# A change to a kernel

A Trainium2 kernel in raw Bass. Each change is traced through the code before it is run; then its result is given, and at the end why.

## The inputs

From the reference program:

~~~python
kernel_name = 'mk_gnn_preln_d4_gnn_r32_57c94d'
~~~

The reference program's inputs, by name, type and shape:

~~~text
x: float32 [3125, 64]
src: int32 [50000]
dst: int32 [50000]
edge_attr_16: float32 [50000, 16]
edge_attr_3: float32 [50000, 3]
edge_weight: float32 [50000]
L0_gnn_We: float32 [16, 64]
L0_gnn_be: float32 [64]
L0_gnn_W1: float32 [64, 64]
L0_gnn_b1: float32 [64]
L0_gnn_W2: float32 [64, 64]
L0_gnn_b2: float32 [64]
L2_gnn_W_node: float32 [3, 64, 64]
L2_gnn_W_e1: float32 [3, 3, 64]
L2_gnn_b_e1: float32 [3, 64]
L2_gnn_W_e2: float32 [3, 64, 64]
L2_gnn_b_e2: float32 [3, 64]
L2_gnn_Wa1: float32 [3, 131, 64]
L2_gnn_ba1: float32 [3, 64]
L2_gnn_Wa2: float32 [3, 64, 1]
L2_gnn_ba2: float32 [3, 1]
L2_gnn_bias: float32 [3, 64]
L2_gnn_ln_g: float32 [3, 64]
L2_gnn_ln_b: float32 [3, 64]
L3_gnn_W: float32 [64, 128]
L3_gnn_bn_gamma: float32 [64]
L3_gnn_bn_beta: float32 [64]
L3_gnn_bn_mean: float32 [64]
L3_gnn_bn_var: float32 [64]
~~~

## The kernel

This version passes the check below. Parts that the changes do not touch are left out, as marked.

~~~python
from contextlib import ExitStack
import concourse.bass as bass
from concourse import mybir
F32 = mybir.dt.float32
BF16 = mybir.dt.bfloat16
F16 = mybir.dt.float16
I16 = mybir.dt.int16
I32 = mybir.dt.int32
ALU = mybir.AluOpType
ACT = mybir.ActivationFunctionType
AX_X = mybir.AxisListType.X
N, E, D = 3125, 50000, 64
LO, HI = 125, 25
EP, EJ = 125, 400
DA, DB = 16, 3
T = 416
K = 4
U = 8
CH = 4
UC = U // CH
CT = K * UC
BODY = K * U
NB = T // BODY
assert NB * BODY == T and T >= E // 128 + HI
R = 4
# ... lines 26 to 28 left out
C = 24
# ... lines 30 to 34 left out
CB = 4
CG = -(-HI // CB)
CW = CB * LO
BINS = HI * CG
PER2 = 11
PER_U = (5, 6)
PER_BODY = PER2 * U // 2
STEPS_D = NB * PER_BODY
TABLE_W = 576
assert STEPS_D >= T - 1 + BINS - HI and STEPS_D <= TABLE_W and HI - (CG - 1) * CB == 1
EV = 2
EO = 4
DB0 = 6
# ... lines 48 to 50 left out
assert NR + NG * GB == HI
# ... lines 52 to 56 left out
assert sum(CHUNKS) == GC and GR * CHUNKS[0] == 2 * SG and CR * GR == 2 * 2 * SG
JR = 8
EP_L0, EP_L2, EP_L3 = 0, 1, 1 + LAYERS
AB, AP, MW = 7, 68, 96
assert (AB - 1) * AP + MW <= 512 and 4 * AB >= HI and AP > D
# ... lines 62 to 64 left out
def gnn_kernel(nc, x, src, dst, edge_attr_16, edge_attr_3, edge_weight,
# ... lines 66 to 68 left out
    with ExitStack() as ctx:
# ... lines 70 to 73 left out
        rows_dst = nc.dram_tensor("rows_dst", [128 * T, C], F32).ap()
        rows_src = nc.dram_tensor("rows_src", [128 * T, C2], F32).ap()
        dense = nc.dram_tensor("dense", [CG, 128, HI, CW], F32).ap()
# ... lines 77 to 80 left out
        steps_of = nc.dram_tensor("steps_of", [3, BINS + 1], F32).ap()
        starts = nc.dram_tensor("starts", [2, HI], F32).ap()
        iota_row = sb("iota_row", [128, 128])
        iota_row_b = sb("iota_row_b", [128, 128], BF16)
        iota_col_h = sb("iota_col_h", [128, CW], F16)
        iota_p = sb("iota_p", [128, 1])
        ident = sb("ident", [128, 128])
# ... lines 88 to 91 left out
        zeros = sb("zeros", [128, CW])
        zeros_b = sb("zeros_b", [128, 512], BF16)
        acc_at = sb("acc_at", [1, 2, T], I32)
        tab_at = sb("tab_at", [1, 2, T], I32)
# ... lines 96 to 98 left out
        stage = sb("stage", [EP, 2, SG, C])
# ... lines 100 to 113 left out
        assert spare_at + 4 * 128 <= 5 * HI * D
# ... lines 115 to 121 left out
        wl0 = sb("wl0", [K * C, K, D])
# ... lines 123 to 126 left out
        wz = sb("wz", [K * C, K, D])
        wt = sb("wt", [K * C, K // 2, 2 * D])
# ... lines 129 to 149 left out
        def carve(shape, dt=F32):
# ... lines 151 to 154 left out
            assert used[0] + w <= WORDS, (used[0], w)
            a = arena[0:shape[0], used[0]:used[0] + w]
            used[0] += w
            if dt != F32:
                a = a.bitcast(dt)[:, 0:n]
            if len(shape) > 2:
                names = "abcd"[:len(shape) - 1]
                a = a.rearrange(f"p ({' '.join(names)}) -> p {' '.join(names)}",
                                **{x: d for x, d in zip(names, shape[1:])})
            return a
# ... lines 165 to 170 stand in the diff
        key_of = carve([1, TABLE_W], I32)
        bin_end = carve([1, BINS], I32)
        used[0] = WORDS - HI * (CG * CB)
        deg_parts = carve([128, HI, CG * CB])
        used[0] = 0
        key = carve([EP, 2, EJ])
        lo = carve([EP, 2, EJ])
        hi = carve([EP, 2, EJ])
        ta = carve([EP, 2, EJ])
# ... lines 180 to 184 left out
        iota_t = carve([128, TABLE_W])
        bin_col = carve([128, 10])
        start_col = carve([128, 2])
        bin_end_f = carve([1, BINS])
        tables_from = used[0]
        begun = carve([128, 2, TABLE_W])
        bin_of = carve([1, TABLE_W])
        turn_of = carve([1, TABLE_W])
        used[0] = tables_from
        earlier = carve([128, HI, GC + 1])
# ... lines 195 to 224 left out
        fill = carve([128, T // 8, C])
        fill2 = carve([128, T // 4, C2])
        at16 = carve([EP, EJ, DA])
        dst_one = carve([EP, 2, GC, GP], BF16)
        assert used[0] <= KEEP_FROM, (used[0], KEEP_FROM)
        used[0] = 0
        pay = carve([128, CH, CT, C])
        pay2 = carve([128, CH, CT, C2])
        rows = carve([128, U, K, 2 * D])
        oh = carve([128, R, K, 128])
        payT = carve([K * C, R, 128])
        s1 = carve([128, R, 2, K, D])
        msg = carve([128, R, K, MW])
        dense_from = used[0]
        all_rows = carve([128, T, C])
        rows_to = used[0]
        used[0] = dense_from
        lhs = carve([128, PER2, 3, 128], BF16)
        rhs = carve([128, PER2, CW], BF16)
        ev = carve([128, EO, CW])
        assert used[0] <= rows_to
        used[0] = rows_to
        lo_col = carve([128, T])
        src_blk = carve([128, T])
        src_all = carve([128, T])
        w_parts = carve([128, T, 3], BF16)
        rel_key = carve([128, CG, T])
        assert used[0] <= KEEP_FROM
# ... lines 253 to 261 left out
        assert used[0] <= (CG - 1) * NR * CW + HI * LO
        used[0] = 0
        kept = carve([128, CG - 1, NR, CW])
        kept_last = carve([128, HI, LO])
        slots_from = used[0]
        slots = carve([128, NG, GB, CW])
        oT = carve([128, 2, CW])
# ... lines 269 to 272 left out
        ps = ctx.enter_context(nc.psum_tensor("ps", [128, 8, 512], F32))
        flat = ps[:].rearrange("p b c -> p (b c)")
        TURN_AT = 6 * 512
        def projected(q, width):
            return flat[0:LO, q % 2 * 1536:q % 2 * 1536 + PB * 256].rearrange("p (k c) -> p k c", k=PB)[:, :, 0:width]
        def mlp_out(i):
            return ps[0:LO, 2 + i % 2 * 3, 0:PB * D].rearrange("p (k d) -> p k d", k=PB)
        FB = HI // AB
        acc_full = ps[0:LO, 0:FB, 0:AB * AP].rearrange("p g (b c) -> p g b c", b=AB)
        acc_rest = ps[0:LO, FB, 0:(HI - FB * AB) * AP].rearrange("p (b c) -> p b c", c=AP)
        def in_full(a):
# ... lines 284 to 290 stand in the diff
        def payT_ps(bank):
            return ps[0:K * C, bank, 0:128]
        hid_ps = ps[:, 7, 0:256].rearrange("p (q e) -> p q e", q=K // 2)
        ohT_ps = ps[:, 6, 128:128 + K * 64].bitcast(BF16).rearrange("p (k e) -> p k e", k=K)
        loaded = sem("loaded")
        consts = sem("consts")
        dve_consts = sem("dve_consts")
        filled = sem("filled")
        dve_step = sem("dve_step")
        keys_ready = sem("keys_ready")
        keys_turned = sem("keys_turned")
        keys_copied = sem("keys_copied")
# ... lines 303 to 321 left out
        gathered = [sem(f"gathered{u}") for u in range(U)]
# ... lines 323 to 326 left out
        tr_ready = sem("tr_ready")
        payT_ready = sem("payT_ready")
        lin_ready = sem("lin_ready")
        sum_ready = sem("sum_ready")
        msg_ready = sem("msg_ready")
# ... lines 332 to 374 left out
        op_ready = sem("op_ready")
        built = sem("built")
        bank_free = sem("bank_free")
# ... lines 378 to 388 left out
        loads = [(xs[:], x.rearrange("(p h) d -> p h d", p=LO)),
                 (w1s[:], W1), (w2s[:], W2), (b1c[:], b1.unsqueeze(1)),
                 (b2r[:], b2.partition_broadcast(LO)), (w3s[:], W3),
                 (bnc[:, 0:1], bn_gamma.unsqueeze(1)), (bnc[:, 1:2], bn_var.unsqueeze(1))]
# ... lines 393 to 395 left out
        for k in range(K):
            block_loads += [(wl0[C * k:C * k + DA, k, :], We), (wl0[C * k + C_ONE:C * k + C_ONE + 1, k, :], be.unsqueeze(0))]
        def layer_loads(l):
# ... lines 399 to 403 left out
            for k in range(K):
                q, f = k // 2, (k % 2) * D
                r, o = C * k + C_ATT3, C * k + C_ONE
                a += [(wz[r:r + DB, k, :], Wa1[l, 2 * D:2 * D + DB]), (wz[o:o + 1, k, :], ba1[l].unsqueeze(0)),
                      (wt[r:r + DB, q, f:f + D], W_e1[l]), (wt[o:o + 1, q, f:f + D], b_e1[l].unsqueeze(0))]
# ... lines 409 to 412 left out
                    (lnbr[:], ln_b[l].partition_broadcast(LO))]
        def hold(eng, semaphore, value):
            eng.wait_ge(semaphore, value)
            eng.sem_inc(held, 1)
        def load_values(eng, at_, lowest, highest):
            _, values = nc.values_load_multi_w_load_instructions(
                at_, engines=(eng.engine,), min_val=lowest, max_val=highest, skip_runtime_bounds_check_because=
                "the tables are worked out from counts of edges, and every entry is within its bounds by construction")
            return values
# ... lines 422 to 427 stand in the diff
            with ops.Fori(1, NB - 1) as i:
                for u in range(U):
                    turn(i, u, 2, True)
            for u in range(U):
                turn(NB - 1, u, 2, u + 1 < U)
        def of(array, v):
            return array[:, v % R]
        block = ctx.enter_context(nc.Block())
        @block.sync
        def _(sp):
# ... lines 438 to 461 left out
            for i in range(8):
                n = T // 8
# ... lines 464 to 473 left out
            for i in range(4):
                n = T // 4
# ... lines 476 to 480 left out
            for x in range(3):
                sp.dma_start(steps_of[x, 1:BINS + 1].rearrange("(d g) -> d g", d=HI), step_of_bin[:, x, :]).then_inc(starts_out, 16)
            for x in range(3):
                sp.dma_start(steps_of[x:x + 1, 0:1], zero).then_inc(starts_out, 16)
            sp.dma_start(starts[0].unsqueeze(1), d_start[0:HI, :]).then_inc(starts_out, 16)
            sp.dma_start(starts[1].unsqueeze(0), start_of[0:1, :]).then_inc(starts_out, 16)
            sp.wait_ge(starts_out, 16 * 8)
            for h, (b0, n) in enumerate(((0, LO), (LO, BINS - LO))):
                for x, first in enumerate((1, 1, 1, 0, 0)):
                    sp.dma_start(bin_col[0:n, 2 * x + h:2 * x + h + 1],
                                 steps_of[(0, 1, 2, 1, 2)[x], first + b0:first + b0 + n].unsqueeze(1)).then_inc(starts_in, 16)
            for x in range(2):
                sp.dma_start(start_col[0:HI, x:x + 1], starts[x].unsqueeze(1)).then_inc(starts_in, 16)
            sp.dma_start(bin_end_f[:, 0:BINS - 1], steps_of[0:1, 2:BINS + 1]).then_inc(starts_in, 16)
# ... lines 495 to 504 left out
            def stream(ep, frm, to):
                view = frm.rearrange("(p t) c -> p t c", p=128)
                with sp.Fori(0, NB) as i:
                    m = ep * NB + i
                    for c in range(CH):
                        sp.wait_ge(slots_free, m * U + (c + 1) * UC)
                        sp.dma_start(to[:, c, :, :], view[:, bass.ds(i * BODY + c * CT, CT), :]).then_inc(pay_in[c], 16)
# ... lines 512 to 517 left out
            quarter = T // 4
# ... lines 519 to 521 left out
            stream(EP_L0, rows_dst, pay)
            sp.wait_ge(acc_done, 1)
            for g in range(EO):
                sp.wait_ge(ev_out[g], 16 * (1 + len(range(g, BINS, EO))))
# ... lines 526 to 529 left out
            with sp.Fori(0, STEPS) as s:
                with sp.Fori(0, CG - 1) as c:
                    for g in range(NG):
                        sp.wait_ge(slot_used, (s * (CG - 1) + c) * NG + (g + 1))
                        sp.dma_start(slots[:, g], dense[bass.ds(c, 1), :, NR + g * GB:NR + (g + 1) * GB, :].rearrange(
                            "o p b w -> (o p) b w")).then_inc(slot_in[g], 16)
            with sp.Fori(0, LAYERS) as l:
# ... lines 537 to 543 left out
                stream(l + EP_L2, rows_dst, pay)
# ... lines 545 to 552 left out
        def _(pool):
            nc.gpsimd.iota(iota_row[:], [[1, 128]], base=0, channel_multiplier=0, allow_small_or_imprecise_dtypes=True)
            nc.gpsimd.iota(iota_p[:], [[0, 1]], base=0, channel_multiplier=1, allow_small_or_imprecise_dtypes=True)
            nc.gpsimd.iota(iota_t, [[1, TABLE_W]], base=0, channel_multiplier=0, allow_small_or_imprecise_dtypes=True)
# ... lines 557 to 564 left out
            pool.sem_inc(consts, 1)
            nc.gpsimd.memset(stage[:, :, :, 0:C_ONE], 0.0)
            nc.gpsimd.memset(stage[:, :, :, C_ONE:C_ONE + 1], 1.0)
            nc.gpsimd.memset(stage[:, :, :, C_ONE + 1:C], 0.0)
            nc.gpsimd.memset(wl0[:], 0.0)
# ... lines 570 to 576 left out
            nc.gpsimd.memset(fill[:, :, C_KEY + 1:C], 0.0)
# ... lines 578 to 580 left out
            pool.sem_inc(consts, 1)
            def scatter(n, to, copies, places, width, other=None):
                def prepare(i, h, wait):
                    js = bass.ds((i * 2 + h) * SG, SG)
                    if wait:
                        hold(pool, scattered[h], (i + n * G2) * (16 * SG))
                    for lo_c, hi_c, part in copies:
                        if hi_c is None and lo_c == other:
                            nc.gpsimd.tensor_copy(stage[:, h, :, lo_c].bitcast(I32), part[:, js])
                        elif hi_c is None:
                            nc.gpsimd.tensor_copy(stage[:, h, :, lo_c], part[:, js])
                        else:
                            nc.gpsimd.tensor_copy(stage[:, h, :, lo_c:hi_c], part[:, js, 0:hi_c - lo_c])
                    nc.gpsimd.tensor_copy(stage_at[:, h, :], places[:, js]).then_inc(staged, 1)
                def send(h, columns):
                    for j in columns:
                        nc.gpsimd.indirect_dma_start(
                            to, bass.IndirectOffsetOnAxis(ap=stage_at[:, h, j:j + 1], axis=0),
# ... lines 599 to 622 left out
            def gather(ep, p, c_other, frm, width):
                hold(pool, table_in, 32 * (NP * ep + 1))
                with pool.Fori(0, NB) as i:
                    m = ep * NB + i
                    for c in range(CH):
                        pool.wait_ge(pay_in[c], 16 * (m + 1))
                        hold(pool, slots_free, m * U + (c + 1) * UC)
                        for u in range(c * U // CH, (c + 1) * U // CH):
                            for k in range(K):
                                j = (u * K + k) % CT
                                nc.gpsimd.indirect_dma_start(
                                    rows[:, u, k, 0:width], None, frm,
                                    bass.IndirectOffsetOnAxis(ap=p[:, c, j, c_other:c_other + 1].bitcast(I32), axis=0)).then_inc(gathered[u], 16)
# ... lines 636 to 646 left out
        def _(v):
# ... lines 648 to 675 left out
            v.sem_inc(proj_read, 1)
            v.sem_inc(layer_w_free, 1)
            v.sem_inc(turned_read, 1)
# ... lines 679 to 687 left out
            v.sem_inc(dve_consts, 1)
# ... lines 689 to 694 left out
            v.sem_inc(lo_ready, 1)
            nc.vector.tensor_copy(hib, hi)
            link(nc.vector.scalar_tensor_tensor(pair, hi[:, 1, :], float(HI), hi[:, 0, :], ALU.mult, ALU.add))
            v.sem_inc(keys_ready, 1)
# ... lines 699 to 734 left out
            link(nc.vector.tensor_tensor_scan(flat_earlier, ones_b[:, 0:1].to_broadcast([128, HI * (GC + 1)]), flat_earlier, 0.0,
# ... lines 736 to 744 left out
            v.sem_inc(here_ready, 1)
# ... lines 746 to 754 left out
            def look_up(m):
# ... lines 756 to 762 left out
                nc.vector.tensor_tensor(looked[:, m % 2, :, 0:n], earlier[:, :, r0:r0 + n],
                                        base[:, m // NC_, :].unsqueeze(2).to_broadcast([128, HI, n]), ALU.add).then_inc(looked_ready, 1)
            def place(order, to):
                look_up(order * NC_)
                for c in range(NC_):
# ... lines 768 to 789 left out
                    nc.vector.scalar_tensor_tensor(to[:, js], pos_c, float(T), tq, ALU.mult, ALU.add).then_inc(placed, 1)
# ... lines 791 to 834 left out
            link(nc.vector.scalar_tensor_tensor(step_of_bin[:, 2, :], iota_row[0:HI, 0:CG], float(T), step_of_bin[:, 1, :], ALU.mult, ALU.add))
            v.sem_inc(starts_made, 1)
            v.wait_ge(starts_in, 16 * 13)
            link(nc.vector.tensor_tensor(bin_col[:, 2:6], bin_col[:, 2:6], bin_col[:, 6:10], ALU.subtract))
            for h, n in enumerate((LO, BINS - LO)):
# ... lines 840 to 843 left out
            def step_sums(x):
                return ps[0:1, 2 * x:2 * x + 2, 0:TABLE_W // 2]
            link(nc.vector.tensor_scalar(bin_of.rearrange(two, b=2), step_sums(0), -1.0, None, ALU.add))
            link(nc.vector.tensor_scalar(turn_of, bin_of, 1.0 / EV, -(0.5 - 0.5 / EV), ALU.mult, ALU.add))
            link(nc.vector.tensor_scalar(turn_of, turn_of, ROUND, None, ALU.add))
            link(nc.vector.tensor_scalar(turn_of, turn_of, -ROUND, None, ALU.add))
            link(nc.vector.scalar_tensor_tensor(turn_of, turn_of, -float(EV), bin_of, ALU.mult, ALU.add))
            link(nc.vector.tensor_scalar(bank_of, turn_of, 512.0, float(DB0 * 512), ALU.mult, ALU.add))
            link(nc.vector.tensor_scalar(need, bin_of, 1.0, None, ALU.add))
            for x, to, most in ((1, tile_of, T - 1), (2, key_of, CG * T - 1)):
                link(nc.vector.tensor_tensor(turn_of.rearrange(two, b=2), step_sums(x), iota_t[0:1, :].rearrange(two, b=2), ALU.add))
                link(nc.vector.tensor_scalar(to, turn_of, float(most), None, ALU.min))
            for x in range(2):
                ins = nc.vector.tensor_scalar(begun[0:HI, x, 0:T], iota_t[0:HI, 0:T], start_col[0:HI, x:x + 1], None, ALU.is_ge)
            ins.then_inc(starts_ready, 1)
            v.wait_ge(starts_summed, 2)
            for side, bank in ((1, 5), (0, 6)):
                block_of, bank_no = bin_of[:, 0:T], turn_of[:, 0:T]
                link(nc.vector.tensor_scalar(block_of, ps[0:1, bank, 0:T], -1.0, None, ALU.add))
# ... lines 863 to 867 left out
            link(nc.vector.tensor_scalar(bin_end[:, 0:BINS - 1], bin_end_f[:, 0:BINS - 1], float(PER2), None, ALU.add))
            link(nc.vector.memset(bin_end[:, BINS - 1:BINS], STEPS_D + PER2))
            v.sem_inc(blk_ready, 1)
            src_bits = all_rows[:, :, C_OTHER].bitcast(I32)
            v.wait_ge(all_in, 16 * 4)
            nc.vector.tensor_copy(w_parts[:, :, 0], all_rows[:, :, C_W])
            link(nc.vector.tensor_copy(src_all, src_bits))
            link(nc.vector.tensor_scalar(lo_col, src_all, 1.0 / HI, -0.48, ALU.mult, ALU.add))
            link(nc.vector.tensor_scalar(lo_col, lo_col, ROUND, None, ALU.add))
            link(nc.vector.tensor_scalar(lo_col, lo_col, -ROUND, None, ALU.add))
            link(nc.vector.scalar_tensor_tensor(src_blk, lo_col, -float(HI), src_all, ALU.mult, ALU.add))
            link(nc.vector.scalar_tensor_tensor(src_blk, src_blk, float(LO), all_rows[:, :, C_KEY], ALU.mult, ALU.add))
            for g in range(CG):
                nc.vector.tensor_scalar(rel_key[:, g, :], src_blk, float(-g * CW), None, ALU.add)
            w_rest = all_rows[:, :, C_W]
            for part in range(1, 3):
# ... lines 884 to 903 stand in the diff
                if v_ % UC == 0:
                    v.wait_ge(pay_in[c], 16 * (m + (v_ // U + 1)))
                v.wait_ge(slots_free, m * U + (v_ + U - R + 1))
                j0 = v_ * K % CT
                if weights:
                    nc.vector.tensor_copy(of(msg, v_)[:, :, D], p[:, c, j0:j0 + K, C_W])
                for k in range(K):
                    key_at = p[:, c, j0 + k, c_key:c_key + 1]
                    if turned:
                        nc.vector.tensor_scalar(of(ohb, v_)[:, k, :], iota_row_b[:], key_at, None, ALU.is_equal)
                    ins = nc.vector.tensor_scalar(of(oh, v_)[:, k, :], iota_row_b[:], key_at, None, ALU.is_equal)
# ... lines 915 to 917 left out
            def add_local_rows(m, v_, n1, edge):
                v.wait_ge(lin_ready, m * U + (v_ + 1))
                v.wait_ge(gathered[v_ % U], 16 * K * (m + 1))
                to, at_ = (1, D) if edge else (0, 0)
                sums = by_two(of(s1, v_)[:, to])
                nc.vector.tensor_tensor(sums, local_ps[:, :, :, 0], by_two(rows[:, v_ % U, :, at_:at_ + D]), ALU.add).then_inc(add_a, 1)
                if edge:
                    nc.vector.tensor_tensor(by_two(of(s1, v_)[:, 0]), edge_ps, by_two(rows[:, v_ % U, :, 0:D]), ALU.add)
                v.wait_ge(add_a, n1 + 1)
                nc.vector.tensor_tensor(sums, sums, local_ps[:, :, :, 1], ALU.add).then_inc(add_b, 1)
                v.wait_ge(add_b, n1 + 1)
                nc.vector.tensor_tensor(sums, sums, local_ps[:, :, :, 2], ALU.add).then_inc(sum_ready, 1)
            v.wait_ge(pay_in[0], 16)
            link(nc.vector.memset(msg, 0.0))
            def turn_keys(i, v_):
# ... lines 933 to 952 stand in the diff
            nc.vector.tensor_copy(deg[:, 1, 0:FB * AB].rearrange("p (g b) -> p g b", g=FB), acc_full[:, :, :, D])
            nc.vector.tensor_copy(deg[:, 1, FB * AB:HI], acc_rest[:, :, D])
            nc.vector.tensor_tensor(in_full(hs), in_full(hs), acc_full[:, :, :, 0:D], ALU.add)
            nc.vector.tensor_tensor(in_rest(hs), in_rest(hs), acc_rest[:, :, 0:D], ALU.add).then_inc(acc_read, 1)
            v.wait_ge(acc_read, 1)
            v.sem_inc(hs_ready, 1)
            link(nc.vector.tensor_scalar(deg[:], deg[:], 1.0, None, ALU.add))
            def take_turned(i):
                v.wait_ge(stT_done, i + 1)
                if i >= 2:
                    v.wait_ge(mlp_done, i - 1)
                tp = flat[0:D, TURN_AT:TURN_AT + PB * 128].rearrange("p (k c) -> p k c", k=PB)
# ... lines 965 to 967 left out
            for i in range(NP):
                v.wait_ge(proj_done, i + 2)
                bl = slice(i * PB, (i + 1) * PB)
                nc.vector.tensor_tensor(t1[:, bl, :], mlp_out(i), b2r[:].unsqueeze(1).to_broadcast([LO, PB, D]),
# ... lines 972 to 976 left out
            v.sem_inc(layer1_start, 1)
            link(nc.vector.tensor_scalar(inv_deg[:], deg[:], 1e-30, None, ALU.max))
            v.sem_inc(sqrt_in, 1)
# ... lines 980 to 987 left out
            v.sem_inc(h_ready, CG)
# ... lines 989 to 991 left out
            def next_h(n, first, count, h, h_next):
                bl = bass.ds(first, count)
# ... lines 994 to 999 left out
                nc.vector.tensor_tensor(t1[:, bl, :], t2[:, bl, :], keep[:, bl].unsqueeze(2).to_broadcast([LO, count, D]),
# ... lines 1001 to 1012 left out
            link(nc.vector.memset(msg, 0.0))
# ... lines 1014 to 1016 left out
            with v.Fori(0, LAYERS) as l:
# ... lines 1018 to 1024 left out
                lk(nc.vector.tensor_copy(floor[:], floors[:, bass.ds(l, 1)]))
                v.sem_inc(hs_ready, 1)
                hold(v, table_in, 32 * (NP * l + 1))
                for i in range(NP):
# ... lines 1029 to 1031 left out
                    nc.vector.tensor_tensor(tab2[:, bl, 0:D], y[:, :, 0:D], be2r[:].unsqueeze(1).to_broadcast([LO, PB, D]), ALU.add)
# ... lines 1033 to 1035 left out
                v.sem_inc(node_ready, 1)
# ... lines 1037 to 1041 left out
                v.sem_inc(local_ready, 1)
                def message(m, v_, n1):
                    v.wait_ge(att_ready, n1 + 1)
                    nc.vector.tensor_tensor(of(msg, v_)[:, :, 0:D], of(s1, v_)[:, 0], of(att, v_).unsqueeze(2).to_broadcast([128, K, D]),
                                            ALU.mult).then_inc(msg_ready, 1)
                def turn2(i, u, before, more):
                    m = (l + EP_L2) * NB + i
                    n1 = (l * NB + i) * U + u
                    if before == 0:
                        one_hots(m, u, pay, C_KEY, False, True)
                    if more:
                        one_hots(m, u + 1, pay, C_KEY, False, True)
                    add_local_rows(m, u, n1, True)
                    v.wait_ge(sum_ready, m * U + (u + 1))
                    nc.vector.scalar_tensor_tensor(of(zr, u), of(s1, u)[:, 1], 0.0, wa2r[:].unsqueeze(1).to_broadcast([128, K, D]),
                                                   ALU.max, ALU.mult).then_inc(zr_ready, 1)
                    if before:
                        message(m, u - 1, (l * NB + i) * U + (u - 1))
                    v.wait_ge(zr_ready, n1 + 1)
                    nc.vector.tensor_reduce(of(logit, u), of(zr, u), AX_X, ALU.add).then_inc(logit_ready, 1)
                over_units(v, turn2)
                message((l + EP_L2) * NB + (NB - 1), U - 1, l * (NB * U) + (NB * U - 1))
                hold(v, norm_w, 16 * 3 * (l + 1))
                v.wait_ge(acc_done, l + EP_L2 + 1)
                nc.vector.tensor_tensor(in_full(t1), acc_full[:, :, :, 0:D],
                                        biasr[:].unsqueeze(1).unsqueeze(1).to_broadcast([LO, FB, AB, D]), ALU.add)
                nc.vector.tensor_tensor(in_rest(t1), acc_rest[:, :, 0:D],
                                        biasr[:].unsqueeze(1).to_broadcast([LO, HI - FB * AB, D]), ALU.add).then_inc(acc_read, 1)
# ... lines 1070 to 1074 left out
                v.sem_inc(layer_w_free, 1)
                assert ln[0] == COUNT, ln[0]
# ... lines 1077 to 1080 left out
            v.sem_inc(hs_ready, 1)
            for i in range(NP):
# ... lines 1083 to 1085 left out
                nc.vector.tensor_tensor(t2[:, bl, :], y[:, :, 0:D], bnr[:, 1, :].unsqueeze(1).to_broadcast([LO, PB, D]), ALU.add)
                nc.vector.tensor_copy(t1[:, bl, :], y[:, :, D:2 * D]).then_inc(proj_read, 1)
            v.wait_ge(proj_read, (LAYERS + 2) * NP + 1)
            v.sem_inc(node_ready, 1)
# ... lines 1090 to 1094 left out
            v.sem_inc(local_ready, 1)
            def turn3(i, u, before, more):
                m = i + EP_L3 * NB
                if before == 0:
# ... lines 1099 to 1101 left out
                add_local_rows(m, u, (i + LAYERS * NB) * U + u, False)
# ... lines 1103 to 1107 left out
        def _(a):
# ... lines 1109 to 1111 left out
            a.sem_inc(slot_used, NG)
            for g in range(EO):
                a.sem_inc(ev_out[g], 16)
# ... lines 1115 to 1124 left out
            nc.scalar.copy(dst_f[:], key[:, 1, :]).then_inc(made_rows, 1)
# ... lines 1126 to 1145 left out
            def evict(d, c, at_col, q, g, end):
                blocks = CB if g < CG - 1 else 1
                slot, bank = q % EO, DB0 + q % EV
                b = d * CG + g
                a.wait_ge(ev_out[slot], c * (16 * CB * CG // EO) + 16 * (q // EO + 1))
                hold(a, built, end)
                for r in range(blocks):
                    ins = nc.scalar.activation(ev[:, slot, r * LO:(r + 1) * LO], ps[:, bank, r * LO:(r + 1) * LO], ACT.Copy,
                                               accum_out=deg_parts[:, bass.ds(d, 1), g * CB + r])
                ins.then_inc(ev_ready, 1)
                a.wait_ge(ev_ready, b + 1)
                nc.scalar.copy(ps[:, bank, 0:blocks * LO], zeros[:, 0:blocks * LO]).then_inc(bank_free, 1)
                to = dense[bass.ds(c, 1), :, g * CB:g * CB + blocks, at_col:at_col + LO].rearrange("o p b w -> (o p) b w")
                a.dma_start(to, ev[:, slot, 0:blocks * LO].rearrange("p (b w) -> p b w", b=blocks)).then_inc(ev_out[slot], 16)
            def ends_of(d):
                return load_counts(a, bin_end[0:1, bass.ds(d * CG, CG)], PER2 + 1, PER2 + STEPS_D)
# ... lines 1162 to 1170 left out
            def payload(m, v_, bank):
                a.wait_ge(slots_free, m * U + (v_ + U - R + 1))
                a.wait_ge(tr_ready, m * U + (v_ + 1))
                nc.scalar.copy(of(payT, v_), payT_ps(bank)).then_inc(payT_ready, 1)
            def take_turned(ph):
                for i in range(NP):
# ... lines 1177 to 1179 left out
                    tp = flat[0:D, TURN_AT:TURN_AT + PB * 128].rearrange("p (k c) -> p k c", k=PB)
                    nc.scalar.copy(hT[:, i % 2, :, 0:LO], tp[:, :, 0:LO]).then_inc(hT_ready, 1)
            for i in range(NP):
# ... lines 1183 to 1185 left out
                first = i % 2 * 3 * 512
                up = flat[0:D, first:first + PB * 128].rearrange("p (k c) -> p k c", k=PB)
# ... lines 1188 to 1193 left out
            with a.Fori(0, STEPS) as s:
                with a.Fori(0, (CG - 1) // 2) as i:
                    for p in range(2):
                        a.wait_ge(slot_used, (s * (CG - 1) + i * 2) * NG + (p + 2) * NG)
                        take(s * CG + i * 2 + p, oT[:, p, :], ps[:, p, 0:CW])
# ... lines 1199 to 1201 left out
            with a.Fori(0, LAYERS) as l:
# ... lines 1203 to 1209 left out
                def turn2(i, u, before, more):
                    m = (l + EP_L2) * NB + i
                    def prepare(v_):
                        payload(m, v_, 6)
                        n1 = (l * NB + i) * U + v_
                        a.wait_ge(hid_done, n1 + 1)
                        nc.scalar.activation(of(hid, v_), hid_ps, ACT.Relu).then_inc(hid_ready, 1)
                        a.wait_ge(ohT_done, n1 + 1)
                        nc.scalar.copy(of(ohT, v_), ohT_ps).then_inc(ohT_ready, 1)
                    if before == 0:
# ... lines 1220 to 1222 left out
                    n1 = (l * NB + i) * U + u
                    a.wait_ge(logit_ready, n1 + 1)
                    nc.scalar.activation(of(att, u), of(logit, u), ACT.Sigmoid, bias=ba2c[:, 0:1]).then_inc(att_ready, 1)
# ... lines 1226 to 1230 left out
            def turn3(i, u, before, more):
                m = i + EP_L3 * NB
                def prepare(v_):
                    a.wait_ge(slots_free, m * U + (v_ + U - R + 1))
                    a.wait_ge(ohT_done, (i + LAYERS * NB) * U + (v_ + 1))
                    nc.scalar.copy(of(ohT, v_), ohT_ps).then_inc(ohT_ready, 1)
                if before == 0:
# ... lines 1238 to 1240 left out
                a.wait_ge(sum_ready, m * U + (u + 1))
                nc.scalar.activation(of(msg, u)[:, :, 0:D], of(s1, u)[:, 0], ACT.Silu).then_inc(msg_ready, 1)
            over_units(a, turn3)
        @block.tensor
        def _(pe):
            def mm(to, lhsT, rhs, start=True, stop=True):
                return nc.tensor.matmul(to, lhsT, rhs, start=start, stop=stop, skip_group_check=True)
            pe.sem_inc(proj_done, 1)
            pe.sem_inc(turned, 2)
            pe.sem_inc(built, PER2)
            pe.wait_ge(keys_ready, 1)
            for x, keys in enumerate((pair, hi[:, 1, :])):
                for g in range(GR):
                    ins = nc.tensor.transpose(ps[0:GC, 5 + x, g * EP:(g + 1) * EP],
                                              keys.rearrange("p (r g) -> p g r", g=GR)[:, g, :], ident[0:EP, 0:EP])
                ins.then_inc(keys_turned, 1)
            for j in range(EJ):
# ... lines 1258 to 1260 left out
                ins = mm(ps[GP * g:GP * (g + 1), r // 20, r % 20 * HI:(r % 20 + 1) * HI], dst_one[:, j // GC % 2, j % GC, :], src_one[:, j, :])
# ... lines 1262 to 1265 left out
            mm(s7[:, 0:HI], same_d, here)
            mm(s7[:, HI:2 * HI], earlier_g, here).then_inc(summed, 1)
            pe.wait_ge(here_ready, 2)
            mm(s7[:, 2 * HI:3 * HI], all_d, total[0:HI, :])
            mm(s7[:, 3 * HI:4 * HI], d_before, total[0:HI, :])
            mm(s7[:, 4 * HI:4 * HI + 1], d_before, row_tiles[0:HI, :]).then_inc(summed, 1)
            for m in range(2 * NC_):
                pe.wait_ge(looked_ready, m + 1)
                for r in range(CHUNKS[m % NC_]):
                    for g in range(GR):
                        of_g = slice(GP * g, GP * (g + 1))
                        ins = mm(ps[0:EP, m % 2 * GR + g, r * HI:(r + 1) * HI], dst_oneT[of_g, m % 2, r * EP:(r + 1) * EP],
# ... lines 1278 to 1280 left out
            for h in range(2):
                ins = nc.tensor.transpose(ps[0:D, 7, h * D:(h + 1) * D], w3d[:, h, :], ident[0:D, 0:D])
            ins.then_inc(w3_turned, 1)
            pe.wait_ge(here_ready, 3)
            mm(s7[0:HI, 0:1], d_before[:, 0:HI], bin_incl[:, CG - 1:CG]).then_inc(summed, 1)
            pe.wait_ge(starts_ready, 1)
            for x, column in enumerate((None, 2, 4)):
                for half in range(2):
                    ts = slice(half * (TABLE_W // 2), (half + 1) * (TABLE_W // 2))
                    for h, n in enumerate((LO, BINS - LO)):
                        weights = one_each[0:n, 0:1] if column is None else bin_col[0:n, column + h:column + h + 1]
                        ins = mm(ps[0:1, 2 * x + half, 0:TABLE_W // 2], weights, begun[0:n, h, ts], start=h == 0, stop=h == 1)
            ins.then_inc(starts_summed, 1)
            pe.wait_ge(starts_ready, 2)
            for x in range(2):
                ins = mm(ps[0:1, 5 + x, 0:T], one_each[0:HI, 0:1], begun[0:HI, x, 0:T])
            ins.then_inc(starts_summed, 1)
            pe.wait_ge(blk_ready, 1)
            for g in range(EV):
                ins = mm(ps[:, DB0 + g, 0:CW], zeros_b[:, 0:128], zeros_b[:, 0:CW], stop=False)
# ... lines 1301 to 1319 stand in the diff
                for b in range(FB + 1):
                    ins = mm(ps[:, b, :], zeros_b[:, 0:128], zeros_b[:], stop=False)
                return ins
            def finish_pass():
                mm(ps[:, FB, :], zeros_b[:, 0:128], zeros_b[:], start=False).then_inc(acc_done, 1)
            def load_unit(table_, side, i, v_, highest):
                return load4(table_[0:1, side, bass.ds(i * BODY + v_ * K, K)], 0, highest)
            def turn_payload(m, v_, bank):
                c = v_ % U // UC
                if v_ % UC == 0:
                    pe.wait_ge(pay_in[c], 16 * (m + (v_ // U + 1)))
                j = v_ * K % CT
                nc.tensor.transpose(payT_ps(bank), pay[:, c, j:j + K, :].rearrange("p k c -> p (k c)"), ident[:]).then_inc(tr_ready, 1)
            def sum_up(i, m, v_, side):
                offs = load_unit(acc_at, side, i, v_, ACC_LAST)
                pe.wait_ge(oh_ready, m * U + (v_ + 1))
                pe.wait_ge(msg_ready, m * U + (v_ + 1))
                for k in range(K):
                    ins = mm(flat[:, bass.ds(offs[k], MW)], of(oh, v_)[:, k, :], of(msg, v_)[:, k, :], start=False, stop=False)
                ins.then_inc(slots_free, 1)
            clear(0).then_inc(slots_free, U)
            def turn0(i, u, before, more):
                if before == 0:
                    turn_payload(i, u, 5)
# ... lines 1344 to 1355 stand in the diff
            pe.wait_ge(bank_free, EV + BINS)
            finish_pass()
            def turn_next(i):
                for k in range(PB):
                    ins = nc.tensor.transpose(flat[0:D, TURN_AT + k * 128:TURN_AT + k * 128 + LO], hs[:, i * PB + k, :],
                                              ident[0:LO, 0:LO])
                ins.then_inc(stT_done, 1)
            def second_product(i):
                pe.wait_ge(uT_ready, i + 1)
                if i >= 2:
                    pe.wait_ge(proj_read, i)
                for k in range(PB):
                    ins = mm(mlp_out(i)[:, k, :], uT[:, i % 2, k, 0:LO], w2s[:])
# ... lines 1369 to 1371 left out
            for i in range(NP):
# ... lines 1373 to 1375 left out
                mm(ps[0:D, i % 2 * 3, :].rearrange("p (k c) -> p k c", c=128)[:, :, 0:LO], w1s[:], hT[:, i % 2, 0:4, 0:LO])
                mm(ps[0:D, i % 2 * 3 + 1, 0:LO], w1s[:], hT[:, i % 2, 4, 0:LO]).then_inc(mlp_done, 1)
# ... lines 1378 to 1382 left out
            def times(bank, h, b, bin_, width, half, first, last):
                return mm(ps[half * D:(half + 1) * D, bank, 0:width], h[:, b, :], bin_, start=first, stop=last)
            def turn(n, frm, count):
                pe.wait_ge(oT_ready, n + 1)
                pe.wait_ge(turned_read, n + 1)
                for k in range(count):
                    ins = nc.tensor.transpose(ps[0:LO, 7, k * 128:(k + 1) * 128], frm[:, k * LO:(k + 1) * LO], ident[:])
                ins.then_inc(turned, 1)
            with pe.Fori(0, STEPS // 2) as s2:
                for half, h in enumerate((hs, hs2)):
                    s = s2 * 2 + half
                    with pe.Fori(0, (CG - 1) // 2) as i:
                        for p in range(2):
                            c = i * 2 + p
                            flat_kept = kept.rearrange("p c b w -> p (c b w)")
                            def kept_bin(b):
                                return flat_kept[0:LO, bass.ds(c * (NR * CW) + b * CW, CW)]
                            if p == 0:
                                pe.wait_ge(h_ready, (s + 1) * CG)
                            for g in range(NG):
                                pe.wait_ge(slot_in[g], (s * (CG - 1) + c + 1) * 16)
                                for j in range(GB):
                                    b = NR + g * GB + j
                                    if b < 2 * NR:
                                        times(p, h, b - NR, kept_bin(b - NR), CW, 0, b == NR, False)
                                    ins = times(p, h, b, slots[0:LO, g, j, :], CW, 1 if b < 2 * NR else b % 2,
# ... lines 1409 to 1418 left out
            def project(ph, w, width):
                turn_next(0)
                for i in range(NP):
                    q = ph * NP + i
                    hold(pe, hT_ready, q + 1)
                    if i + 1 < NP:
                        turn_next(i + 1)
                    hold(pe, proj_read, q)
                    for k in range(PB):
                        ins = mm(projected(i, width)[:, k, :], hT[:, i % 2, k, 0:LO], w[:, 0:width])
                    ins.then_inc(proj_done, 1)
            def turn_one_hots(m, v_):
                pe.wait_ge(oh_ready, m * U + (v_ + 1))
                for k in range(K):
                    ins = nc.tensor.transpose(ohT_ps[:, k, :], of(ohb, v_)[:, k, :], ident_b[:])
                ins.then_inc(ohT_done, 1)
            def add_local(v_, offs):
                table_rows = local_b.rearrange("p h s d -> p (h s d)")
                for k in range(K):
                    ins = mm(ps[:, 4 + k // 2, k % 2 * LT:(k % 2 + 1) * LT], ohT[0:LO, v_ % R, k, :],
                             table_rows[:, bass.ds(offs[k], LT)], start=k % 2 == 0)
                return ins
            with pe.Fori(0, LAYERS) as l:
                hold(pe, layer_w, 16 * LW * (l + 1))
                nc.tensor.transpose(ps[0:D, 7, 0:D], wn[:], ident[0:D, 0:D]).then_inc(w_mm, 1)
                hold(pe, w_prep, 2 * l + 1)
                mm(ps[0:D, 7, 128:128 + 2 * D], wnT[:], wa1[:].rearrange("p s d -> p (s d)")).then_inc(w_mm, 1)
                hold(pe, w_prep, 2 * l + 2)
                hold(pe, hs_ready, l + 2)
                project(l + 1, wcat, 3 * D)
                hold(pe, proj_read, (l + 2) * NP + 1)
                clear(l + EP_L2)
                hold(pe, local_ready, l + 1)
                def turn2(i, u, before, more):
                    m = (l + EP_L2) * NB + i
                    n1 = (l * NB + i) * U + u
                    def hidden(v_):
                        pe.wait_ge(payT_ready, m * U + (v_ + 1))
                        for q in range(K // 2):
                            ins = mm(hid_ps[:, q, :], wt[:, q, :], of(payT, v_))
                        ins.then_inc(hid_done, 1)
                        turn_one_hots(m, v_)
                    offs = load_unit(tab_at, 1, i, u, (HI - 1) * LT)
                    if before == 0:
                        turn_payload(m, u, 6)
                        hidden(u)
                    pe.wait_ge(ohT_ready, n1 + 1)
                    if more:
                        turn_payload(m, u + 1, 6)
                    pe.wait_ge(hid_ready, n1 + 1)
                    pe.wait_ge(sum_ready, m * U + u)
                    add_local(u, offs)
                    for q in range(K // 2):
                        mm(edge_ps[:, q].rearrange("p k d -> p (k d)"), of(hid, u)[:, q, :], we2[:], start=False)
                        ins = mm(local_ps[:, q, :, 0, :], of(payT, u), wz[:, 2 * q:2 * q + 2, :], start=False)
                    ins.then_inc(lin_ready, 1)
                    if more:
                        hidden(u + 1)
                    if before == 2:
                        sum_up(i, m, u - 2, 1)
                over_units(pe, turn2)
                for v_ in (U - 2, U - 1):
                    sum_up(NB - 1, (l + EP_L2) * NB + (NB - 1), v_, 1)
# ... lines 1482 to 1487 left out
            def turn3(i, u, before, more):
                m = i + EP_L3 * NB
                offs = load_unit(tab_at, 0, i, u, (HI - 1) * LT)
                if before == 0:
                    turn_one_hots(m, u)
                pe.wait_ge(ohT_ready, (i + LAYERS * NB) * U + (u + 1))
                pe.wait_ge(sum_ready, m * U + u)
                add_local(u, offs).then_inc(lin_ready, 1)
                if more:
                    turn_one_hots(m, u + 1)
                if before == 2:
                    sum_up(i, m, u - 2, 0)
            over_units(pe, turn3)
            for v_ in (U - 2, U - 1):
                sum_up(NB - 1, EP_L3 * NB + NB - 1, v_, 0)
# ... lines 1503 to 1527 left out
~~~

## The check

Each version is built for the chip and then run in the instruction-level simulator with its race detector on. The run must end, and the outputs must be finite and agree with the reference within bounds. A version can fail by a data race, a semaphore race, a deadlock, NaN or inf, wrong values, a read of memory that it has not written, or a refusal by the build. The simulator fills memory that was never written with NaN and refuses most reads of bytes that still belong to an earlier tile.

## Change 1, to the kernel above

~~~diff
--- before.py
+++ after.py
@@ -165,6 +165,7 @@
         TABLES = 4 * TABLE_W + BINS + 1
         KEEP_FROM = WORDS - TABLES - HI * (CG * CB)
         used[0] = KEEP_FROM
+        assert KEEP_FROM % 4 == 0 and TABLE_W % 4 == 0 and PER_BODY % 4 == 0
         bank_of = carve([1, TABLE_W], I32)
         need = carve([1, TABLE_W], I32)
         tile_of = carve([1, TABLE_W], I32)
@@ -284,7 +285,8 @@
             return a[:, 0:FB * AB].rearrange("p (g b) d -> p g b d", g=FB)
         def in_rest(a):
             return a[:, FB * AB:HI]
-        lin = ps[:, 4, 0:K * D].rearrange("p (k d) -> p k d", k=K)
+        def lin(u):
+            return ps[:, 4, u % 2 * K * D:(u % 2 + 1) * K * D].rearrange("p (k d) -> p k d", k=K)
         LT = 3 * D
         local_ps = ps[:, 4:6, 0:2 * LT].rearrange("p q (k s d) -> p q k s d", k=2, s=3)
         edge_ps = ps[:, 4:6, 2 * LT:2 * LT + 2 * D].rearrange("p q (k d) -> p q k d", k=2)
@@ -422,6 +424,19 @@
         def load_counts(eng, at_, lowest, highest):
             _, values = nc.values_load_multi_w_load_instructions(at_, engines=(eng.engine,), min_val=lowest, max_val=highest)
             return values
+        def first_step(u):
+            return u // 2 * PER2 + u % 2 * PER_U[0]
+        def fours(eng, tables):
+            held_values = {}
+            def fetch(i, u):
+                lo_, hi_ = first_step(u) // 4, (first_step(u) + PER_U[u % 2] - 1) // 4
+                for q in range(lo_, hi_ + 1):
+                    if u == 0 or q > (first_step(u) - 1) // 4:
+                        for name, (table_, lowest, highest) in tables.items():
+                            values = load_values(eng, table_[0:1, bass.ds(i * PER_BODY + 4 * q, 4)], lowest, highest)
+                            for k in range(4):
+                                held_values[name, 4 * q + k] = values[k]
+            return held_values, fetch
         def over_units(ops, turn):
             for u in range(U):
                 turn(0, u, min(u, 2), True)
@@ -884,20 +899,18 @@
                 link(nc.vector.tensor_tensor(w_rest, w_rest, w_parts[:, :, part - 1], ALU.subtract))
                 link(nc.vector.tensor_copy(w_parts[:, :, part], w_rest))
             flat_keys = rel_key.rearrange("p g t -> p (g t)")
+            operand_at, fetch_operands = fours(v, {"tile": (tile_of, 0, T - 1), "key": (key_of, 0, CG * T - 1)})
             def dense_operands(i, u):
-                first = u // 2 * PER2 + u % 2 * PER_U[0]
-                at_ = i * PER_BODY + first
-                n = PER_U[u % 2]
-                tiles_at = load_values(v, tile_of[0:1, bass.ds(at_, n)], 0, T - 1)
-                keys_at = load_values(v, key_of[0:1, bass.ds(at_, n)], 0, CG * T - 1)
-                for k in range(n):
+                first = first_step(u)
+                for k in range(PER_U[u % 2]):
                     slot = (first + k) % PER2
-                    v.wait_ge(built, at_ + (k + 1))
+                    tile_at, key_at = operand_at["tile", first + k], operand_at["key", first + k]
+                    v.wait_ge(built, i * PER_BODY + (first + k + 1))
                     nc.vector.scalar_tensor_tensor(
-                        lhs[:, slot], iota_row_b[:].unsqueeze(1).to_broadcast([128, 3, 128]), lo_col[:, bass.ds(tiles_at[k], 1)],
-                        w_parts[:, bass.ds(tiles_at[k], 1), :].rearrange("p o c -> p (o c)").unsqueeze(2).to_broadcast([128, 3, 128]),
+                        lhs[:, slot], iota_row_b[:].unsqueeze(1).to_broadcast([128, 3, 128]), lo_col[:, bass.ds(tile_at, 1)],
+                        w_parts[:, bass.ds(tile_at, 1), :].rearrange("p o c -> p (o c)").unsqueeze(2).to_broadcast([128, 3, 128]),
                         ALU.is_equal, ALU.mult)
-                    nc.vector.tensor_scalar(rhs[:, slot, :], iota_col_h[:], flat_keys[:, bass.ds(keys_at[k], 1)], None,
+                    nc.vector.tensor_scalar(rhs[:, slot, :], iota_col_h[:], flat_keys[:, bass.ds(key_at, 1)], None,
                                             ALU.is_equal).then_inc(op_ready, 1)
             def one_hots(m, v_, p, c_key, weights, turned):
                 c = v_ % U // UC
@@ -933,20 +946,22 @@
                 v.wait_ge(tr_ready, i * U + (v_ + 1))
                 nc.vector.tensor_copy(of(payT, v_), payT_ps(5)).then_inc(payT_ready, 1)
             def turn0(i, u, before, more):
+                if u == 0:
+                    fetch_operands(i, u)
                 if before == 0:
                     one_hots(i, u, pay, C_KEY, True, False)
                     turn_keys(i, u)
                 if more:
                     one_hots(i, u + 1, pay, C_KEY, True, False)
                 dense_operands(i, u)
+                if u + 1 < U:
+                    fetch_operands(i, u + 1)
                 if more:
                     turn_keys(i, u + 1)
                 v.wait_ge(lin_ready, i * U + (u + 1))
-                v.wait_ge(gathered[u], 16 * K * (i + 1))
-                nc.vector.tensor_tensor(of(s1, u)[:, 0], lin, rows[:, u, :, 0:D], ALU.add).then_inc(sum_ready, 1)
-                v.wait_ge(sum_ready, i * U + (u + 1))
-                nc.vector.tensor_scalar(of(msg, u)[:, :, 0:D], of(s1, u)[:, 0], 0.0, None, ALU.max).then_inc(msg_ready, 1)
+                nc.vector.tensor_scalar(of(msg, u)[:, :, 0:D], lin(u), 0.0, None, ALU.max).then_inc(msg_ready, 1)
             over_units(v, turn0)
+            v.sem_inc(sum_ready, NB * U)
             v.wait_ge(acc_done, 1)
             v.wait_ge(bank_free, EV + BINS)
             nc.vector.tensor_reduce(deg[:, 0, :], deg_parts[0:LO].rearrange("p d s -> p s d")[:, 0:HI, :], AX_X, ALU.add)
@@ -1301,19 +1316,22 @@
             ins.then_inc(bank_free, EV)
             def load4(at_, lowest, highest):
                 return load_values(pe, at_, lowest, highest)
+            step_at, fetch_steps = fours(pe, {"bank": (bank_of, DB0 * 512, (DB0 + EV - 1) * 512), "need": (need, 1, BINS)})
+            at_least_one = pe.alloc_register("at_least_one")
             def dense_steps(i, u):
-                first = u // 2 * PER2 + u % 2 * PER_U[0]
-                at_ = i * PER_BODY + first
-                n = PER_U[u % 2]
-                banks = load_values(pe, bank_of[0:1, bass.ds(at_, n)], DB0 * 512, (DB0 + EV - 1) * 512)
-                needs = load_counts(pe, need[0:1, bass.ds(at_, n)], 1, BINS)
-                for k in range(n):
+                if u == 0:
+                    fetch_steps(i, u)
+                first = first_step(u)
+                for k in range(PER_U[u % 2]):
                     slot = (first + k) % PER2
-                    hold(pe, bank_free, needs[k])
-                    pe.wait_ge(op_ready, at_ + (k + 1))
+                    pe.reg_alu(at_least_one, step_at["need", first + k], 1, ALU.max)
+                    hold(pe, bank_free, at_least_one)
+                    pe.wait_ge(op_ready, i * PER_BODY + (first + k + 1))
                     for part in range(3):
-                        ins = mm(flat[:, bass.ds(banks[k], CW)], lhs[:, slot, part, :], rhs[:, slot, :], start=False, stop=False)
+                        ins = mm(flat[:, bass.ds(step_at["bank", first + k], CW)], lhs[:, slot, part, :], rhs[:, slot, :], start=False, stop=False)
                     ins.then_inc(built, 1)
+                if u + 1 < U:
+                    fetch_steps(i, u + 1)
             def clear(ep):
                 if not (isinstance(ep, int) and ep == 0):
                     pe.wait_ge(acc_read, ep)
@@ -1344,12 +1362,14 @@
                 pe.wait_ge(payT_ready, i * U + (u + 1))
                 if more:
                     turn_payload(i, u + 1, 5)
-                if before:
-                    pe.wait_ge(sum_ready, i * U + u)
-                mm(ps[:, 4, 0:K * D], of(payT, u), wl0[:].rearrange("p k d -> p (k d)")).then_inc(lin_ready, 1)
-                dense_steps(i, u)
+                if before == 2:
+                    pe.wait_ge(msg_ready, i * U + (u - 1))
+                mm(ps[:, 4, u % 2 * K * D:(u % 2 + 1) * K * D], of(payT, u), wl0[:].rearrange("p k d -> p (k d)"))
+                pe.wait_ge(gathered[u], 16 * K * (i + 1))
+                mm(lin(u), ident[:], rows[:, u, :, 0:D], start=False).then_inc(lin_ready, 1)
                 if before == 2:
                     sum_up(i, i, u - 2, 1)
+                dense_steps(i, u)
             over_units(pe, turn0)
             for v_ in (U - 2, U - 1):
                 sum_up(NB - 1, NB - 1, v_, 1)
~~~

### Trace

1. Hunks in order.
 - An assert on `KEEP_FROM`, `TABLE_W` and `PER_BODY` modulo 4.
 - `lin` becomes `lin(u)`, two 256-column halves of PSUM bank 4.
 - `first_step` and `fours` load the dense tables in groups of four.
 - The vector `dense_operands` uses those held values for `tile_of` and `key_of`.
 - The vector `turn0` loses the add of `rows` and its `sum_ready` increment and wait. It reads `lin(u)` straight into `msg`, and one `v.sem_inc(sum_ready, NB * U)` follows.
 - The tensor `dense_steps` uses held values and a register `at_least_one` for the `bank_free` wait.
 - The tensor `turn0` waits on `msg_ready` instead of `sum_ready`, adds `rows` by an identity matmul, and runs `sum_up` before `dense_steps`.

2. Assert. CG = 7, BINS = 175, TABLES = 4*576 + 175 + 1 = 2480, and HI*(CG*CB) = 25*28 = 700; both are multiples of 4. PER_BODY = 11*8/2 = 44 and TABLE_W = 576 are also multiples. `WORDS` is left out, so its remainder is not settled on the page.

3. Does `fours` load every step before use? `first_step` gives 0, 5, 11, 16, 22, 27, 33, 38 for u = 0..7.
 - u=0 loads groups 0 and 1 (steps 0-7); steps 0-4 are used.
 - u=1 uses 5-10: groups above (5-1)//4 = 1, so group 2 is loaded.
 - u=2 uses 11-15: group 3. u=3 uses 16-21: groups 4, 5. u=4 uses 22-26: group 6.
 - u=5 uses 27-32: groups 7, 8. u=6 uses 33-37: group 9. u=7 uses 38-43: group 10.
 Each group is loaded once, before its first use. At i=12 the last load ends at 12*44+44 = 572, within 576. The `if u == 0` fetch in both engines restarts each body, so nothing crosses a loop edge. `held_values` keeps up to 88 values per engine; how registers are allocated and released is not shown.

4. `dense_operands`: `v.wait_ge(built, i * PER_BODY + (first + k + 1))` is the old `at_ + (k + 1)` unchanged. With the initial `pe.sem_inc(built, PER2)`, step s needs steps through s-11 done, so slot s % 11 is free. Closed.

5. `dense_steps`: `reg_alu(at_least_one, ..., 1, ALU.max)` precedes each hold. `need` is `bin_of + 1`, intended to be at least 1, so the maximum changes no value. The register is rewritten only by later instructions of the same sequencer, after the wait that uses it. Whether the builder takes these operand forms is not visible.

6. `sum_ready` count. Layer 0 formerly raised it by 13*8 = 104; now one increment of 104 follows `over_units(v, turn0)`. The first later wait, `pe.wait_ge(sum_ready, m * U + u)` with m = 13 and u = 0, asks for 104. The printed layer-0 waits on it are removed on both engines. The count matches.

7. Identity matmul operands. `ident` is fp32 [128,128]; `rows[:, u, :, 0:D]` is fp32 [128,4,64], 256 moving columns; the output is 256 columns of one bank. `mm` with `start=False` follows the first `mm` (start=True) on the same half, so its bits are set and it adds. Does the next unit's start=True hurt the other half? It clears the bits of all of bank 4, not the data, and by then the other half has had both matmuls in tensor program order. Values stay right.

8. `rows` availability and reuse. `pe.wait_ge(gathered[u], 16 * K * (i + 1))` precedes the read. The Pool rewrites a chunk only after `slots_free`, incremented by `sum_up` of those units, which comes after the identity matmul on the same engine. TensorE matmuls complete in order. Closed.

9. Deadlock. At tensor unit u the needs include `payT_ready` for u (vector turn u-1), `msg_ready` through u-2 (vector turn u-2), and gathers that depend on `sum_up` of the body before. The vector turn u-1 reaches `turn_keys(i, u)` after `dense_operands(i, u-1)`, which needs `built` from 11 steps earlier, in units up to u-3 or so. Vector `one_hots` for u+1 waits for `slots_free` through unit u-3, done in tensor turn u-1 before `dense_steps(u-1)`. No cycle is seen.

10. Are the accumulators and `msg` safe? `one_hots` for v_ waits for the slot of unit v_-4 before `msg` is written, and the new relu writes the same slot. `sum_up` still waits on `msg_ready`. The relu reads `lin(u)` after `lin_ready`, now raised by the second matmul. Closed.

11. Is the reuse of a half safe? The tensor wait is `pe.wait_ge(msg_ready, i * U + (u - 1))`. For i=0, u=2 it asks for 1: unit 0 has been read, and unit 2 takes the half of unit 0. For i=1, u=0 it asks for 7: units 0-6 read, and unit 8 takes unit 6's half. By address the halves are safe, through the last trip too, since U is even.

12. Is bank 4 safe as a bank? The two halves are columns 0-255 and 256-511 of the same 2 KiB bank, on all 128 partitions. Take i=0, u=2. The tensor engine waits for `payT_ready` 3 and `msg_ready` 1, then writes columns 0-255. The vector read of unit 1, `nc.vector.tensor_scalar(of(msg, u)[:, :, 0:D], lin(u), ...)`, takes columns 256-511 and raises `msg_ready` to 2, which nobody has waited for.
 Could another wait order it? `payT_ready` 3 comes from `turn_keys(i, u + 1)` in vector turn 1, which is printed before that turn's `lin` read. `op_ready` comes from `dense_operands`, earlier still. `sum_up` for unit 1 waits for `msg_ready` 2, but it is issued in turn 3. So no printed edge orders the write of `lin(2)` after the read of `lin(1)`.
 The overlap is likely in time as well. After the `payT` copy the vector engine goes directly to the `lin` read of 256 fp32 columns, while the tensor engine released by that copy does one transpose into bank 5 and then the `lin` matmul.

13. Does it matter that the columns differ? The Trainium skill's page "PSUM — Partial Sum Buffer" states that a TensorE write and a VectorE access in one bank and quadrant collide whether or not the bytes overlap, raise an error, and give wrong read data; its rule is to guard by bank and quadrant. The removed lines did this: `if before: pe.wait_ge(sum_ready, i * U + u)` held the next `lin` write until the previous read was over. Elsewhere the printed kernel keeps to it: bank 6 in `turn2` is switched between `payT_ps` and `ohT_ps` only after `ohT_ready` or `payT_ready`, and the dense banks alternate 6 and 7.

14. Could unit 1 after unit 0 already meet it? At i=0, u=1, `before` is 1, so no `msg_ready` wait is made at all. Unit 1's matmuls into columns 256-511 are free to run while the vector engine reads unit 0. The first trip is therefore exposed.

15. Weighing. The loads, counts, accumulate flags and slot reuse hold up. The one fault found is the unordered write and read of bank 4 in neighbouring units, present from unit 1 of layer 0 and in every later unit. The byte ranges are disjoint, so a detector by bytes alone would let it through, and the numbers would then be right; the check names bank conflicts, though. The forecast is a PSUM bank conflict between the tensor engine's `lin` write and the vector engine's read of the other half.

Verdict before the run: it fails with a data race (chance of passing: 30 in 100).

### Result

The version failed with a data race.

~~~text
PsumBankConflict: PSUM bank conflict (core 0): PE WRITE(ps) and the earlier DVE READ(ps) both use PSUM bank 4, partitions 0-31, and nothing orders them: the earlier instruction is DVE instruction #902 and engine PE is only synchronized with DVE instructions through #901.
Prior Instruction I-4187 : DVE TensorScalarPtr wait:S[lin_ready]>=1 out=[dt.float32@arena_set+9600:[[35700, 128], [96, 4], [1, 64]]] in=[dt.float32@ps_set+2048:[[4096, 128], [1, 256]], 0] op0=AluOpType.max reverse0=False op1=AluOpType.bypass reverse1=False apply_transpose=False is_tensor_scalar_addr=False is_scalar_tensor_tensor=False is_tensor_tensor_scan=False negate_second_output=False  update:S[msg_ready]++1
Current Instruction I-13762 :  PE Matmult out=[dt.float32@ps_set+2304:[[4096, 128], [1, 256]]] in=[dt.float32@wl0_set:[[256, 96], [1, 256]], dt.float32@arena_set+7168:[[35700, 96], [1, 128]]] start_tensor_calc=True stop_tensor_calc=True tile_size=(128, 128) tile_position=(0, 0) 
~~~

## Trying a fix

Steps 12 and 14 found it: DVE instruction #902 reads ps at byte 2048, `lin(0)`, under `lin_ready` 1, while I-13762 writes at 2304, `lin(1)`; both lie in bank 4. At `before == 1` no wait exists, and `u - 1` is one read too few.

~~~diff
--- before.py
+++ after.py
@@ -1363,6 +1363,6 @@
                 if more:
                     turn_payload(i, u + 1, 5)
-                if before == 2:
-                    pe.wait_ge(msg_ready, i * U + (u - 1))
+                if before:
+                    pe.wait_ge(msg_ready, i * U + u)
                 mm(ps[:, 4, u % 2 * K * D:(u % 2 + 1) * K * D], of(payT, u), wl0[:].rearrange("p k d -> p (k d)"))
                 pe.wait_ge(gathered[u], 16 * K * (i + 1))
~~~

Unit u now writes bank 4 only after all u earlier relus of the trip have read it. The vector turn u-1 raises that count before needing anything from tensor turn u: its payload transpose, `lin_ready` and `built` steps come from earlier tensor turns, so no cycle arises. Banks 0-3, 5, 6 and 7 are taken, so a second bank is unavailable. A hidden fault in the held table values remains the main risk. Chance of passing: 84 in 100.

The patched version passed the check.

The run confirms the wait for every earlier read of bank 4; the patched version was not run on a chip. The patch cures the fault and gives up the overlap that the two halves allowed.

- "byte 2048" is wrong: `ps_set+2048` counts fp32 elements, 4*512, and so does 2304.
- "no wait exists" holds for `msg_ready` alone; `payT_ready` is waited on.
- "a second bank is unavailable" does not follow: `payT_ps(5)` takes 128 of bank 5's 512 columns, so guarded sharing was open.

## Why change 1 failed

The deciding rule is that of the Trainium skill's page "PSUM — Partial Sum Buffer": guard by bank and quadrant, not by address. Before the change, `pe.wait_ge(sum_ready, i * U + u)` under `if before:` protected these lines.

On a chip. It would be harmed if the accesses overlap: the page measured TensorE writes against VectorE reads at disjoint columns as collisions, with wrong read data and status 1004.

The trace in hindsight. A clause of step 15 is false: it says that the check names bank conflicts, but the printed list of failures names a data race and no bank conflict; the run showed that the detector works by bank. Step 14 decided the case, and step 12 supplied the missing edge for the following unit. Recounted: 104 = 13*8 for `sum_ready`, 572 = 12*44 + 44 for the tables, and the groups loaded per unit all agree.

Step 2 left `WORDS` open; the message's `arena_set` row of 35700 suggests `KEEP_FROM` = 35700 - 2480 - 700 = 32520, a multiple of 4. Step 3 left open how the registers of the held values are allocated, and step 5 whether the builder takes the operands of `reg_alu`; the program was built, and the patched version passed with those lines unchanged. No second fault showed.

To carry over. When a PSUM buffer is split in two so that a wait can be relaxed, check that the halves lie in different banks or different quadrants, and trace the first units, where a guard such as `before == 2` makes no wait at all.
